# Rework of the pass boundary: first-move norm, projection slot order, FFN schedule, last value tile and shift output bank

A Trainium2 kernel in raw Bass, reviewed for correctness before it was run.

## The reference

~~~python
import numpy as np
import jax
import jax.numpy as jnp
def _softmax(x, axis=-1):
    return jax.nn.softmax(x, axis=axis)
def _gelu(x):
    return jax.nn.gelu(x, approximate=True)
def _silu(x):
    return jax.nn.silu(x)
def _sigmoid(x):
    return jax.nn.sigmoid(x)
def _layernorm(x, axis=-1, eps=1e-05):
    m = jnp.mean(x, axis=axis, keepdims=True)
    v = jnp.var(x, axis=axis, keepdims=True)
    return (x - m) / jnp.sqrt(v + eps)
def _scatter_add(tgt, idx, src, axis=0):
    return tgt.at[idx].add(src)
def _segment_sum(src, seg, n):
    return jax.ops.segment_sum(src, seg, n)
kernel_name = 'mk_prb_d1_jaxref_r8_68d156'
def setup_inputs(seed: int=0):
    np.random.seed(seed)
    _w = jnp.asarray
    def _L0_attn_setup():
        import jax, jax.numpy as jnp
        import numpy as np
        EPS = 1e-06
        def rms(z):
            return z / jnp.sqrt(jnp.mean(z * z, axis=-1, keepdims=True) + EPS)
        def polar_orthogonal(W, iters=12):
            X = W / (jnp.linalg.norm(W) + 1e-08)
            def body(X, _):
                Xn = 1.5 * X - 0.5 * (X @ X.T @ X)
                return (Xn, None)
            X, _ = jax.lax.scan(body, X, None, length=iters)
            return X
        def _reference_tuple_inner(x, Wq, Wv, Wc, identity, W_lh, W_rh):
            B, T, C = x.shape
            O_lh = polar_orthogonal(W_lh)
            O_rh = polar_orthogonal(W_rh)
            q = jnp.einsum('btc,dc->btd', x, Wq)
            v = jnp.einsum('btc,dc->btd', x, Wv)
            def step(h, q_t):
                h_new = rms(h @ O_lh.T + q_t @ O_rh.T)
                return (h_new, h_new)
            h0 = jnp.broadcast_to(identity, (B, C))
            _, qs = jax.lax.scan(step, h0, jnp.swapaxes(q, 0, 1))
            qs = jnp.swapaxes(qs, 0, 1)
            Y = jnp.einsum('btc,dc->btd', qs * v, Wc)
            return (Y, qs)
        key = jax.random.key(seed)
        ks = jax.random.split(key, 8)
        B, T, C = (4, 512, 128)
        s = 1.0 / np.sqrt(C)
        x = jax.random.normal(ks[0], (B, T, C), dtype=jnp.float32)
        Wq = jax.random.normal(ks[1], (C, C), dtype=jnp.float32) * s
        Wv = jax.random.normal(ks[2], (C, C), dtype=jnp.float32) * s
        Wc = jax.random.normal(ks[3], (C, C), dtype=jnp.float32) * s
        identity = jax.random.uniform(ks[4], (C,), dtype=jnp.float32)
        W_lh = jax.random.normal(ks[5], (C, C), dtype=jnp.float32) * s
        W_rh = jax.random.normal(ks[6], (C, C), dtype=jnp.float32) * s
        return {'x': x, 'Wq': Wq, 'Wv': Wv, 'Wc': Wc, 'identity': identity, 'W_lh': W_lh, 'W_rh': W_rh}
    _L0_attn_in = _L0_attn_setup()
    def _L0_ffn_setup():
        import jax, jax.numpy as jnp
        import numpy as np
        INPUT_SIZE = 128
        OUTPUT_SIZE = 128
        key = jax.random.key(seed)
        kx, kt, kp, ktn, kpn = jax.random.split(key, 5)
        x = jax.random.normal(kx, (8, 256, INPUT_SIZE), dtype=jnp.float32)
        theta = jax.random.normal(kt, (INPUT_SIZE, OUTPUT_SIZE), dtype=jnp.float32) * 0.02
        phi = jax.random.normal(kp, (INPUT_SIZE, OUTPUT_SIZE), dtype=jnp.float32) * 0.02
        theta_noise = jax.random.normal(ktn, (INPUT_SIZE, OUTPUT_SIZE), dtype=jnp.float32) * 0.01
        phi_noise = jax.random.normal(kpn, (INPUT_SIZE, OUTPUT_SIZE), dtype=jnp.float32) * 0.01
        return {'x': x, 'theta': theta, 'phi': phi, 'theta_noise': theta_noise, 'phi_noise': phi_noise}
    _L0_ffn_in = _L0_ffn_setup()
    _d = {'L0_attn_x': _L0_attn_in['x'], 'L0_attn_Wq': _L0_attn_in['Wq'], 'L0_attn_Wv': _L0_attn_in['Wv'], 'L0_attn_Wc': _L0_attn_in['Wc'], 'L0_attn_identity': _L0_attn_in['identity'], 'L0_attn_W_lh': _L0_attn_in['W_lh'], 'L0_attn_W_rh': _L0_attn_in['W_rh'], 'L0_ffn_theta': _L0_ffn_in['theta'], 'L0_ffn_phi': _L0_ffn_in['phi'], 'L0_ffn_theta_noise': _L0_ffn_in['theta_noise'], 'L0_ffn_phi_noise': _L0_ffn_in['phi_noise']}
    _x0 = _d['L0_attn_x']
    _d['L0_attn_x'] = jax.random.normal(jax.random.fold_in(jax.random.key(seed), 1), (8, 512, 128), dtype=_x0.dtype)
    del _x0
    return _d
def reference(L0_attn_x, L0_attn_Wq, L0_attn_Wv, L0_attn_Wc, L0_attn_identity, L0_attn_W_lh, L0_attn_W_rh, L0_ffn_theta, L0_ffn_phi, L0_ffn_theta_noise, L0_ffn_phi_noise):
    def _L0_attn_ref(x, Wq, Wv, Wc, identity, W_lh, W_rh):
        import jax, jax.numpy as jnp
        import numpy as np
        EPS = 1e-06
        def rms(z):
            return z / jnp.sqrt(jnp.mean(z * z, axis=-1, keepdims=True) + EPS)
        def polar_orthogonal(W, iters=12):
            X = W / (jnp.linalg.norm(W) + 1e-08)
            def body(X, _):
                Xn = 1.5 * X - 0.5 * (X @ X.T @ X)
                return (Xn, None)
            X, _ = jax.lax.scan(body, X, None, length=iters)
            return X
        def _reference_tuple_inner(x, Wq, Wv, Wc, identity, W_lh, W_rh):
            B, T, C = x.shape
            O_lh = polar_orthogonal(W_lh)
            O_rh = polar_orthogonal(W_rh)
            q = jnp.einsum('btc,dc->btd', x, Wq)
            v = jnp.einsum('btc,dc->btd', x, Wv)
            def step(h, q_t):
                h_new = rms(h @ O_lh.T + q_t @ O_rh.T)
                return (h_new, h_new)
            h0 = jnp.broadcast_to(identity, (B, C))
            _, qs = jax.lax.scan(step, h0, jnp.swapaxes(q, 0, 1))
            qs = jnp.swapaxes(qs, 0, 1)
            Y = jnp.einsum('btc,dc->btd', qs * v, Wc)
            return (Y, qs)
        return _reference_tuple_inner(x, Wq, Wv, Wc, identity, W_lh, W_rh)[0]
    def _L0_ffn_ref(x, theta, phi, theta_noise, phi_noise):
        import jax, jax.numpy as jnp
        import numpy as np
        INPUT_SIZE = 128
        OUTPUT_SIZE = 128
        real = jnp.einsum('bti,io->bto', x, jnp.cos(theta + theta_noise))
        imag = jnp.einsum('bti,io->bto', x, jnp.sin(phi + phi_noise))
        return jnp.sqrt(real * real + imag * imag)
    x = L0_attn_x
    xn = _layernorm(x, axis=-1)
    x = x + _L0_attn_ref(xn, L0_attn_Wq, L0_attn_Wv, L0_attn_Wc, L0_attn_identity, L0_attn_W_lh, L0_attn_W_rh) + _L0_ffn_ref(xn, L0_ffn_theta, L0_ffn_phi, L0_ffn_theta_noise, L0_ffn_phi_noise)
    return x
_drawn_inputs = setup_inputs
def setup_inputs(seed=0):
    import zlib
    import numpy as np
    out = dict(_drawn_inputs(seed))
    spreads = {}
    factors = {'L0_attn_identity': 4.661, 'L0_ffn_theta': 8.0, 'L0_ffn_theta_noise': 8.0}
    for name, (base, spread) in spreads.items():
        noise = np.random.default_rng([zlib.crc32(name.encode()), seed]).standard_normal(out[name].shape)
        drawn = base * np.exp(spread * noise) if base else spread * noise
        out[name] = jnp.asarray(drawn.astype(out[name].dtype))
    for name, factor in factors.items():
        out[name] = (out[name] * factor).astype(out[name].dtype)
    return out
~~~

## The kernel before

This version passed the check below.

Parts that the change does not touch are left out, as marked.

~~~python
from contextlib import ExitStack
import math
import concourse.bass as bass
from concourse import mybir
ALU = mybir.AluOpType
ACT = mybir.ActivationFunctionType
F32 = mybir.dt.float32
BF16 = mybir.dt.bfloat16
I32 = mybir.dt.int32
LN_EPS = 1e-5
RMS_EPS = 1e-6
NORM_EPS = 1e-8
POLAR_ITERS = 12
STEPS = 32
START = 4
TERMS = 8
DECAY = 0.72
START_WEIGHT = 0.36
TOL = 2e-5
TWO_PI_A = 6.28125
TWO_PI_B = 0.0019350051879882812
TWO_PI_C = 2.0 * math.pi - TWO_PI_A - TWO_PI_B
ROUND = 12582912.0
SIN_MAX = 3.1415925
def bass_layer(nc, x, Wq, Wv, Wc, identity, W_lh, W_rh, theta, phi, theta_noise, phi_noise, out):
    B, T, C = x.shape
    P = C
    NCHUNK = T // STEPS
    BANK = 512
    BT = BANK // P
    BATCHES = STEPS // BT
    STORES = (4, 8, 12, 16, 20, 24, 28, 30, 32)
    assert P == 128 and B * NCHUNK == P and START % 2 == 0
    E = P + 1
    PITCH = P + 2
    EPS_COL = math.sqrt(RMS_EPS * C)
    MOVES = [(j, p) for p in range(2) for j in range(0 if p else START, STEPS, 2)]
    LAST = len(MOVES)
    GUESSES = LAST - STEPS // 2
    HOPS = [j % STEPS for j in range(START - TERMS, START, 2)]
    OWN = START // 2
    ORDER = (7, 0, 1, 2, 3, 4, 5, 6)
# ... lines 43 to 45 left out
        return s > 0 and step_of(s) == STEPS - 1
    def bounds_before(s):
        return sum(ends_pass(i) for i in range(s))
    CHECK = bounds_before(LAST)
    PAIRS = [*range(START // 2, STEPS // 2), *range(START // 2)]
    def uz(j):
        return (j // 2) * 4 + (3 if j % 2 else 0)
    def turn_of(j):
        return ORDER.index(j // BT) + 1
    PAIRS_A = {m: (m + 2,) for m in range(14)}
    TILES_A = {0: 4, 2: 5, 4: 6, 6: 7}
    FFN_A = {8: 0, 10: 1, 12: 2, **{m: m - 11 for m in range(GUESSES, GUESSES + 13)}}
    V7_COPIED = 10
    ROWS_AT = (0, 1, 2, 3, 4)
    V_A = {8: (14,), 9: (15,)}
    V_B = {m: m for m in range(14)}
    V_COPIED = {1: (0,), 3: (1,), 5: (2,), 7: (3,), 9: (4,), 11: (5,), 13: (6,)}
    SD_AT = {0: 6, 3: 7}
    assert GUESSES == 14
    ctx = ExitStack()
    with ctx:
        def sb(name, shape, dt=F32):
            return ctx.enter_context(nc.sbuf_tensor(name, shape, dt))
        def sem(name):
            return ctx.enter_context(nc.semaphore(name))
        bank = [ctx.enter_context(nc.psum_tensor(f"bank{i}", [P, BANK], F32)) for i in range(8)]
        X = sb("X", [P, STEPS, C])
        XN = sb("XN", [P, STEPS, C])
        XF = sb("XF", [P, STEPS, C])
        OUT = sb("OUT", [P, STEPS, C])
        XNT = sb("XNT", [P, STEPS * P])
        VT = sb("VT", [P, STEPS * P])
        UZ = sb("UZ", [P, STEPS // 2 * 4, PITCH])
        W = sb("W", [P, PITCH])
        WMID = sb("WMID", [P, PITCH])
        WT = [sb(f"WT{i}", [P, P]) for i in range(2)]
        WTM = [sb(f"WTM{i}", [P, P]) for i in range(2)]
        EDGE = [sb(f"EDGE{i}", [P, B, NCHUNK]) for i in range(2)]
        HOPE = sb("HOPE", [P, B, NCHUNK])
        SUM = [sb(f"SUM{i}", [P, P]) for i in range(2)]
        DIAG = sb("DIAG", [P, P])
        SQE = sb("SQE", [P, PITCH])
        SQM = sb("SQM", [P, PITCH])
        SSE = sb("SSE", [P, 2])
        SSM = sb("SSM", [P, 1])
        SSY = sb("SSY", [P, 1])
        SSU = sb("SSU", [P, STEPS // 2])
        GROWN = sb("GROWN", [P, 1])
        CROSS = sb("CROSS", [P, 1])
        SQU = sb("SQU", [P, PITCH])
        SQY = sb("SQY", [P, P])
        RT = sb("RT", [P, STEPS])
        RINV = sb("RINV", [P, STEPS])
        RTG = sb("RTG", [P, 1])
        RING = sb("RING", [P, 1])
        EINV = sb("EINV", [P, 1])
        EINV2 = sb("EINV2", [P, 1])
        REND = sb("REND", [P, 1])
        RSTART = sb("RSTART", [P, 1])
        SHIFTED = sb("SHIFTED", [P, P])
        E0COL = sb("E0COL", [P, 1])
        PV = sb("PV", [P, 4, P])
        DIFF = sb("DIFF", [P, P])
# ... lines 109 to 111 left out
        SAMES = sb("SAMES", [1, P])
        SAME = sb("SAME", [1, 1])
        FLAG = sb("FLAG", [1, 2], I32)
        STATS = sb("STATS", [P, STEPS, 6])
        MV = sb("MV", [P, STEPS, 2])
        SD = sb("SD", [P, STEPS])
        RSTD = sb("RSTD", [P, STEPS])
        WQ = sb("WQ", [P, P])
        WV = sb("WV", [P, P])
        WC = sb("WC", [P, P])
        WVT = sb("WVT", [P, P])
        WCT = sb("WCT", [P, P])
        MNT = sb("MNT", [P, 3, P])
        MNTD = sb("MNTD", [P, P])
        M = sb("M", [P, P])
        O2T = sb("O2T", [P, P])
        OL = sb("OL", [P, P])
        WP = [sb(f"WP{m}", [P, P]) for m in range(2)]
        PX = [sb(f"PX{m}", [P, P]) for m in range(2)]
        PXT = [[sb(f"PXT{m}_{par}", [P, P]) for m in range(2)] for par in range(2)]
        PP = [sb(f"PP{m}", [P, P]) for m in range(2)]
        SSW = sb("SSW", [P, 2])
        NRM = sb("NRM", [P, 2])
        NRE = sb("NRE", [P, 2])
        NRI = sb("NRI", [P, 2])
        NRH = sb("NRH", [P, 2])
        ROOT_OF_ONE = sb("ROOT_OF_ONE", [P, 2])
        H0 = sb("H0", [P, 1])
        IDENT = sb("IDENT", [P, P])
        IDENT15 = sb("IDENT15", [P, P])
        ONES = sb("ONES", [P, P])
        ONES16 = sb("ONES16", [P, P], BF16)
        EPS_LN = sb("EPS_LN", [P, 1])
        ANG = sb("ANG", [P, 2, P])
        NOISE = sb("NOISE", [P, 2, P])
        TURN = sb("TURN", [P, 2, P])
        CS = sb("CS", [P, 2 * P])
        FSQ = sb("FSQ", [P, 2, 2, 2 * P])
        FS = sb("FS", [P, 2, 2, P])
        FR = sb("FR", [P, 2, 2, P])
        x_view = x.rearrange("b (k j) c -> (b k) j c", j=STEPS)
        out_view = out.rearrange("b (k j) c -> (b k) j c", j=STEPS)
        names = """wp_loaded w_loaded h0_loaded ang_loaded ones_ready consts_ready ident_ready id15_ready
            polar_ss polar_tot polar_nrm polar_inv polar_nre polar_half wp_transposed w_transposed wt_copied
            gram_done pp_done next_done nextt_done px_copied ol_done ol_copied
            stats_done mv_done sd_done rstd_done xn_done xt_done xt_copied
            mt_done mt_copied m_done m_copied o2_done o2_copied nt_done nt_copied ntd_copied g_done
            hop_done hop_copied rows_done uz_done uz_copied v_done v7_done v_copied v7_copied
            ang_sum turn_a turn_b turn_c turn_d cs_done
            ffn_done ffn_sq ffn_sum ffn_root xf_done h0_placed edge_init eps_ready
            shift_placed e0_placed size2_done tol_ready
            pv_done y_done rinv_done out_done diff_done diff2_done same_tot same_row flag_ready stored
            redo_y redo_w redo_ss redo_r redo_t redo_wt redo_pv redo_yo redo_rinv redo_out redo_diag redo_end
            redo_edge edges""".split()
        S = {n: sem(n) for n in names}
# ... lines 167 to 177 left out
        OT = PXT[POLAR_ITERS % 2]
        GRAM, NEXT, NEXTT, PRE = bank[0:2], bank[2:4], bank[4:6], bank[6:8]
        YB, PB, TB = bank[0:3]
        FB, FILL, PJ = bank[5], bank[5], bank[6:8]
        HB, XB = bank[4:6], [*bank[6:8], bank[6], *([bank[3]] * 5)]
        VB = [*([bank[4]] * 7), bank[3]]
        ROWS = TB[:, 0:P]
        TM, SHIFT_OUT = bank[3][:, 0:P], bank[5][:, P:P + 1]
        OUT_BANKS = [bank[i][:, 0:P] for i in (4, 6, 7)]
        def split(ap):
            return ap.rearrange("p (b k) -> p b k", b=B)
        def edge_new(buf):
            return buf[:, :, 1:NCHUNK]
        def edge(buf):
            return buf[:, :, :].rearrange("p b k -> p (b k)")
        def ends(ap):
            return split(ap)[:, :, 0:NCHUNK - 1]
        def tile(j):
            return slice(j * P, (j + 1) * P)
        def stationary(s):
# ... lines 198 to 202 left out
        def _(sp):
            sp.dma_start(WP[0][:, :], W_lh).then_inc(S["wp_loaded"], 16)
            for b in ORDER:
                sp.dma_start(X[:, b * BT:(b + 1) * BT, :], x_view[:, b * BT:(b + 1) * BT, :]).then_inc(x_loaded[b], 16)
                if b == 0:
                    for src, dst in ((Wv, WV), (Wc, WC), (Wq, WQ)):
# ... lines 209 to 242 left out
        def _(pool):
# ... lines 244 to 251 left out
            pool.wait_ge(S["ang_loaded"], 4 * 16)
            pool.tensor_tensor(ANG[:, :, :], ANG[:, :, :], NOISE[:, :, :], ALU.add).then_inc(S["ang_sum"], 1)
            pool.wait_ge(S["ang_sum"], 1)
            pool.tensor_scalar(ANG[:, 0, :], ANG[:, 0, :], math.pi / 2, None, ALU.add).then_inc(S["ang_sum"], 1)
            pool.wait_ge(S["ang_sum"], 2)
            pool.tensor_scalar(TURN[:, :, :], ANG[:, :, :], 0.5 / math.pi, ROUND, ALU.mult,
                               ALU.add).then_inc(S["turn_a"], 1)
            pool.wait_ge(S["turn_a"], 1)
            pool.tensor_scalar(TURN[:, :, :], TURN[:, :, :], ROUND, None, ALU.subtract).then_inc(S["turn_b"], 1)
            def rows_normalised(i):
                pool.wait_ge(S["rstd_done"], i + 1)
                for t in range(ORDER[i] * BT, (ORDER[i] + 1) * BT):
                    pool.tensor_scalar(XN[:, t, :], X[:, t, :], MV[:, t, 0:1], RSTD[:, t:t + 1],
                                       ALU.subtract, ALU.mult).then_inc(S["xn_done"], 1)
            def ffn_sum(f, m):
                pool.wait_ge(S["ffn_sq"], f + 1)
                if m + 2 <= GUESSES:
                    pool.wait_ge(cross_ready, m + 2)
                if f >= 2:
                    pool.wait_ge(S["ffn_root"], f - 1)
                pool.tensor_tensor(FS[:, f % 2, :, :], FSQ[:, f % 2, :, 0:P], FSQ[:, f % 2, :, P:2 * P],
                                   ALU.add).then_inc(S["ffn_sum"], 1)
            def ffn_added(f, m):
                pool.wait_ge(S["ffn_root"], f + 1)
                if m + 2 <= GUESSES:
                    pool.wait_ge(cross_ready, m + 2)
                pool.tensor_tensor(XF[:, 2 * f:2 * f + 2, :], X[:, 2 * f:2 * f + 2, :], FR[:, f % 2, :, :],
                                   ALU.add).then_inc(S["xf_done"], 1)
            for i in range(BATCHES):
                rows_normalised(i)
            for m in range(GUESSES):
                if m - 2 in FFN_A:
                    ffn_added(FFN_A[m - 2], m)
                if m in FFN_A:
                    ffn_sum(FFN_A[m], m)
            pool.wait_ge(wt_ready, GUESSES + 1)
            pool.tensor_tensor(SIZE2[:, :], edge(EDGE[(CHECK + 1) % 2]), edge(EDGE[(CHECK + 1) % 2]),
                               ALU.mult).then_inc(S["size2_done"], 1)
            for j in range(STEPS):
                m = GUESSES + j // 2
                if j // BT < BATCHES - 1:
                    pool.wait_ge(S["v_copied"], j // BT + 1)
                else:
                    pool.wait_ge(S["v7_copied"], 1)
                if j % 2:
                    pool.wait_ge(wt_ready, m + 2)
                    wt = WT[(m + 1) % 2]
                else:
                    pool.wait_ge(wtm_ready, j // 2 + 1)
                    wt = WTM[m % 2]
                if j >= 4:
                    pool.wait_ge(S["y_done"], j - 3)
                pool.tensor_tensor(PV[:, j % 4, :], VT[:, tile(j)], wt[:, :], ALU.mult).then_inc(S["pv_done"], 1)
                if j % 2 and m - 2 in FFN_A:
                    ffn_added(FFN_A[m - 2], m)
                if j % 2 and m in FFN_A:
                    ffn_sum(FFN_A[m], m)
            def again(p, q, odd):
                pool.wait_ge(S["redo_wt"], redone(p, q, odd) + 1)
                pool.tensor_tensor(PV[:, 0, :], VT[:, bass.ds(q * 2 * P + odd * P, P)], WT[0][:, :],
                                   ALU.mult).then_inc(S["redo_pv"], 1)
            further_passes(pool, lambda: None, again, lambda p: None)
        @block.scalar
        def _(act):
# ... lines 316 to 318 left out
            act.wait_ge(S["polar_tot"], 1)
            act.activation(NRM[:, :], PRE[0][:, 0:2], ACT.Sqrt).then_inc(S["polar_nrm"], 1)
            act.wait_ge(S["wp_transposed"], 1)
            for m in range(2):
                act.copy(PXT[0][m][:, :], PRE[1][:, m * P:(m + 1) * P]).then_inc(pxt_copied[m], 1)
            def deviations(i):
                b = ORDER[i]
                act.wait_ge(S["mv_done"], (i + 1) * BT)
                act.activation(SD[:, b * BT:(b + 1) * BT], MV[:, b * BT:(b + 1) * BT, 1:2], ACT.Sqrt,
                               bias=EPS_LN[:, :]).then_inc(S["sd_done"], 1)
            def xt_copied(i):
                b = ORDER[i]
                act.wait_ge(S["xt_done"], i + 1)
                act.copy(XNT[:, b * BANK:(b + 1) * BANK], XB[i][:, :]).then_inc(S["xt_copied"], 1)
            for it in range(POLAR_ITERS - 1):
                if it == 0:
                    act.wait_ge(S["polar_inv"], 1)
                    for m in range(2):
                        act.wait_ge(S["next_done"], m + 1)
                        act.activation(PX[m][:, :], NEXT[m][:, 0:P], ACT.Identity,
                                       scale=NRI[:, m:m + 1]).then_inc(S["px_copied"], 1)
                    for m in range(2):
                        act.wait_ge(S["nextt_done"], m + 1)
                        act.activation(PXT[1][m][:, :], NEXTT[m][:, 0:P], ACT.Identity,
                                       scale=NRI[:, m:m + 1]).then_inc(pxt_copied[m], 1)
                else:
                    for m in range(2):
# ... lines 346 to 371 left out
            def root_of_state(s):
                act.wait_ge(ss_ready, s + 1)
                if not ends_pass(s) or s == LAST:
                    j = step_of(s)
                    act.activation(RT[:, j:j + 1], SSE[:, s % 2:s % 2 + 1], ACT.Sqrt,
                                   scale=1.0 / C).then_inc(r_ready, 1)
                    return
                e = bounds_before(s)
                act.wait_ge(einv_ready, e + 1)
                act.activation(REND[:, :], SSE[:, s % 2:s % 2 + 1], ACT.Sqrt,
                               scale=EINV2[:, 0:1]).then_inc(rend_ready, 1)
                act.wait_ge(S["e0_placed"], 1)
                act.wait_ge(shifted, e + 1)
                act.activation(RSTART[:, :], SHIFT_OUT, ACT.Identity,
                               bias=E0COL[:, 0:1]).then_inc(r_ready, 1)
            def norm_of_state(s):
                if s == 0:
                    act.wait_ge(S["rows_done"], 1)
                    act.activation(SQE[:, 0:P], ROWS, ACT.Square,
                                   accum_out=SSE[:, 0:1]).then_inc(ss_ready, 1)
                else:
                    act.wait_ge(w_ready, s)
                    act.activation(SQE[:, 0:E], W[:, 0:E], ACT.Square,
                                   accum_out=SSE[:, s % 2:s % 2 + 1]).then_inc(ss_ready, 1)
                root_of_state(s)
            def pair_copied(i):
                q = PAIRS[i]
                act.wait_ge(S["uz_done"], i + 1)
                act.wait_ge(S["uz_copied"], i)
                act.copy(UZ[:, uz(2 * q):uz(2 * q) + 4, 0:P],
                         PJ[i % 2][:, :].rearrange("p (a c) -> p a c", a=4)).then_inc(S["uz_copied"], 1)
            def v_copied(b):
                act.wait_ge(S["v_done"], 2 * b + 2)
                act.copy(VT[:, b * BANK:(b + 1) * BANK], VB[b][:, :]).then_inc(S["v_copied"], 1)
            def ffn_squared(f):
                act.wait_ge(S["ffn_done"], f + 1)
                if f >= 2:
                    act.wait_ge(S["ffn_sum"], f - 1)
                act.activation(FSQ[:, f % 2, :, :], FB[:, :].rearrange("p (a c) -> p a c", a=2),
                               ACT.Square).then_inc(S["ffn_sq"], 1)
            def ffn_root(f):
                act.wait_ge(S["ffn_sum"], f + 1)
                if f >= 2:
                    act.wait_ge(S["xf_done"], f - 1)
                act.activation(FR[:, f % 2, :, :], FS[:, f % 2, :, :], ACT.Sqrt).then_inc(S["ffn_root"], 1)
            norm_of_state(0)
            xt_copied(3)
            for m in range(LAST):
                j = MOVES[m][0]
                if m < GUESSES:
                    act.wait_ge(y1_done, m + 1)
                    act.activation(SQY[:, :], YB[:, 0:P], ACT.Square, scale=1.0 / math.sqrt(C),
                                   accum_out=SSY[:, 0:1]).then_inc(ssy_ready, 1)
                    act.wait_ge(ssy_ready, m + 1)
                    act.wait_ge(cross_ready, m + 1)
                    act.activation(RT[:, j:j + 1], SSY[:, 0:1], ACT.Sqrt, bias=CROSS[:, 0:1]).then_inc(rm_ready, 1)
                else:
                    act.wait_ge(mid_ready, m - GUESSES + 1)
                    act.activation(SQM[:, 0:E], WMID[:, 0:E], ACT.Square, accum_out=SSM[:, 0:1]).then_inc(ssm_ready, 1)
                    act.wait_ge(ssm_ready, m - GUESSES + 1)
                    act.activation(RT[:, j:j + 1], SSM[:, 0:1], ACT.Sqrt, scale=1.0 / C).then_inc(rm_ready, 1)
                if m + 1 < len(PAIRS):
                    pair_copied(m + 1)
                if m - 2 in FFN_A:
                    ffn_root(FFN_A[m - 2])
                norm_of_state(m + 1)
                if m in TILES_A:
                    xt_copied(TILES_A[m])
                if m in FFN_A:
                    ffn_squared(FFN_A[m])
                for b in V_COPIED.get(m, ()):
                    v_copied(b)
                if m in SD_AT:
                    deviations(SD_AT[m])
            def again(p, q, odd):
                act.wait_ge(S["redo_w"], redone(p, q, odd) + 1)
                act.activation(SQE[:, 0:E], W[:, 0:E], ACT.Square, accum_out=SSE[:, 0:1]).then_inc(S["redo_ss"], 1)
                act.wait_ge(S["redo_ss"], redone(p, q, odd) + 1)
                act.activation(RTG[:, :], SSE[:, 0:1], ACT.Sqrt, scale=1.0 / C).then_inc(S["redo_r"], 1)
            further_passes(act, lambda: None, again, lambda p: None)
        @block.vector
        def _(dve):
# ... lines 454 to 457 left out
            for b in (YB, PB):
                dve.memset(b[:, P:E], 0.0).then_inc(S["eps_ready"], 1)
            dve.memset(UZ[:, :, P:E], EPS_COL).then_inc(S["eps_ready"], 1)
            for buf in (*EDGE, HOPE):
                dve.memset(buf[:, :, 0:1], 0.0).then_inc(S["edge_init"], 1)
            dve.wait_ge(S["ident_ready"], 2)
            dve.tensor_scalar(IDENT15[:, :], IDENT[:, :], 1.5, None, ALU.mult).then_inc(S["id15_ready"], 1)
            dve.memset(SHIFTED[:, :], 0.0).then_inc(S["shift_placed"], 1)
            dve.wait_ge(S["shift_placed"], 1)
            dve.tensor_copy(split(SHIFTED[:, :])[:, :, 1:NCHUNK], ends(IDENT[:, :])).then_inc(S["shift_placed"], 1)
            dve.tensor_reduce(E0COL[:, :], split(IDENT[:, :])[:, :, 0], mybir.AxisListType.X,
                              ALU.add).then_inc(S["e0_placed"], 1)
            dve.wait_ge(S["wp_loaded"], 2 * 16)
            for m in range(2):
                dve.tensor_tensor_reduce(out=PP[m][:, :], in0=WP[m][:, :], in1=WP[m][:, :], scale=1.0, scalar=0.0,
                                         op0=ALU.mult, op1=ALU.add,
                                         accum_out=SSW[:, m:m + 1]).then_inc(S["polar_ss"], 1)
            dve.wait_ge(S["polar_nrm"], 1)
            dve.tensor_scalar(NRE[:, :], NRM[:, :], NORM_EPS, None, ALU.add).then_inc(S["polar_nre"], 1)
            dve.wait_ge(S["polar_nre"], 1)
            dve.reciprocal(NRI[:, :], NRE[:, :]).then_inc(S["polar_inv"], 1)
            dve.wait_ge(S["polar_inv"], 1)
            dve.scalar_tensor_tensor(out=NRH[:, :], in0=NRI[:, :], scalar=-0.5, in1=NRI[:, :], op0=ALU.mult,
                                     op1=ALU.mult).then_inc(S["polar_half"], 1)
            def turns_off(n, part):
                dve.wait_ge(S["turn_b"], 1)
                if n:
                    dve.wait_ge(S["turn_c"], n)
                dve.scalar_tensor_tensor(out=ANG[:, :, :], in0=TURN[:, :, :], scalar=-part, in1=ANG[:, :, :],
                                         op0=ALU.mult, op1=ALU.add).then_inc(S["turn_c"], 1)
            def angles_clipped():
                dve.wait_ge(S["turn_c"], 3)
# ... lines 490 to 551 left out
            for h in range(len(HOPS) - 1):
# ... lines 553 to 557 left out
                else:
                    dve.tensor_scalar(SUM[h % 2][:, :], HB[h % 2][:, 0:P], DECAY * DECAY, None,
                                      ALU.mult).then_inc(S["hop_copied"], 1)
                if h == 0:
                    row_mean_var(5)
# ... lines 563 to 579 left out
            def transposed(s):
                if s == 0:
                    dve.wait_ge(S["hop_done"], len(HOPS))
                    dve.tensor_copy(WT[0][:, :], HB[(len(HOPS) - 1) % 2][:, 0:P]).then_inc(wt_ready, 1)
                    return
# ... lines 585 to 592 left out
            def end_prepared(s):
# ... lines 594 to 597 left out
                dve.wait_ge(einv_ready, bounds_before(s + 1) + 1)
                dve.tensor_scalar(DIAG[:, :], IDENT[:, :], EINV[:, 0:1], None, ALU.mult).then_inc(diag_ready, 1)
            def mid(m, j):
                dve.wait_ge(S["eps_ready"], 3)
                dve.wait_ge(S["uz_copied"], min(m, len(PAIRS) - 1) + 1)
                dve.wait_ge(r_ready, m + 1)
                dve.wait_ge(y1_done, m + 1)
                dve.scalar_tensor_tensor(out=WMID[:, 0:E], in0=UZ[:, uz(j), 0:E], scalar=norm_of(m),
                                         in1=YB[:, 0:E], op0=ALU.mult, op1=ALU.add).then_inc(mid_ready, 1)
            def grown(m, j):
                dve.wait_ge(ss_ready, m + 1)
                dve.wait_ge(ssu_ready, m + 1)
                dve.tensor_scalar(GROWN[:, :], SSU[:, j // 2:j // 2 + 1], SSE[:, m % 2:m % 2 + 1], 1.0 / C,
                                  ALU.mult, ALU.mult).then_inc(grown_ready, 1)
            def cross(m, j):
                dve.wait_ge(S["uz_copied"], m + 1)
                dve.wait_ge(r_ready, m + 1)
                dve.wait_ge(grown_ready, m + 1)
                if m == 0:
                    dve.wait_ge(S["rows_done"], 1)
                dve.tensor_tensor_reduce(out=SQM[:, 0:P], in0=W[:, 0:P] if m else ROWS, in1=UZ[:, uz(j) + 2, 0:P],
                                         scale=norm_of(m), scalar=GROWN[:, 0:1], op0=ALU.mult, op1=ALU.add,
                                         accum_out=CROSS[:, 0:1]).then_inc(cross_ready, 1)
            def entry_squared(m, j):
                dve.wait_ge(S["eps_ready"], 3)
                dve.wait_ge(S["uz_copied"], m + 1)
                dve.tensor_tensor_reduce(out=SQU[:, 0:E], in0=UZ[:, uz(j), 0:E], in1=UZ[:, uz(j), 0:E],
                                         scale=1.0 / C, scalar=0.0, op0=ALU.mult, op1=ALU.add,
                                         accum_out=SSU[:, j // 2:j // 2 + 1]).then_inc(ssu_ready, 1)
            def second(m, j):
                dve.wait_ge(y2_done, m + 1)
                dve.scalar_tensor_tensor(out=PB[:, 0:P], in0=UZ[:, uz(j) + 1, 0:P], scalar=norm_of(m),
                                         in1=PB[:, 0:P], op0=ALU.mult, op1=ALU.add).then_inc(pre_ready, 1)
            def end(m, j):
                dve.wait_ge(pre_ready, m + 1)
                dve.wait_ge(rm_ready, m + 1)
                dve.scalar_tensor_tensor(out=W[:, 0:E], in0=UZ[:, uz(j + 1), 0:E], scalar=RT[:, j:j + 1],
                                         in1=PB[:, 0:E], op0=ALU.mult, op1=ALU.add).then_inc(w_ready, 1)
            def mid_transposed(m, j):
                dve.wait_ge(tm_done, j // 2 + 1)
                if j >= 4:
                    dve.wait_ge(S["pv_done"], j - 3)
                dve.tensor_copy(WTM[m % 2][:, :], TM).then_inc(wtm_ready, 1)
            def inverses(m, j):
                dve.wait_ge(rm_ready, m + 1)
                dve.wait_ge(r_ready, m + 2)
                dve.reciprocal(RINV[:, j:j + 2], RT[:, j:j + 2]).then_inc(S["rinv_done"], 1)
            def written(j):
                dve.wait_ge(S["xf_done"], j // 2 + 1)
                dve.wait_ge(S["rinv_done"], j // 2 + 1)
                dve.wait_ge(S["y_done"], j + 1)
                dve.scalar_tensor_tensor(out=OUT[:, j, :], in0=OUT_BANKS[j % 3], scalar=RINV[:, j:j + 1],
                                         in1=XF[:, j, :], op0=ALU.mult, op1=ALU.add).then_inc(S["out_done"], 1)
            transposed(0)
            dve.wait_ge(S["uz_done"], 1)
            dve.tensor_copy(UZ[:, uz(2 * PAIRS[0]):uz(2 * PAIRS[0]) + 4, 0:P],
                            PJ[0][:, :].rearrange("p (a c) -> p a c", a=4)).then_inc(S["uz_copied"], 1)
            for m in range(GUESSES):
                j = MOVES[m][0]
                if m == 0 or m - 1 in ROWS_AT:
                    entry_squared(m, j)
                grown(m, j)
                cross(m, j)
                if ends_pass(m + 1):
                    end_prepared(m)
                second(m, j)
                end(m, j)
                if m in ROWS_AT:
                    rows_prepared(m)
                elif m + 1 < GUESSES:
                    entry_squared(m + 1, j + 2)
                if m == V7_COPIED:
                    dve.wait_ge(S["v7_done"], 2)
                    dve.tensor_copy(VT[:, (BATCHES - 1) * BANK:], VB[BATCHES - 1][:, :]).then_inc(S["v7_copied"], 1)
                transposed(m + 1)
            for m in range(GUESSES, LAST):
                j = MOVES[m][0]
                mid(m, j)
                second(m, j)
                mid_transposed(m, j)
                end(m, j)
                if j:
# ... lines 680 to 682 left out
                else:
# ... lines 684 to 687 left out
                    dve.tensor_scalar(DIAG[:, :], IDENT[:, :], RINV[:, STEPS - 3:STEPS - 2], None,
                                      ALU.mult).then_inc(diag_ready, 1)
                inverses(m, j)
                written(j)
# ... lines 692 to 697 left out
            dve.wait_ge(S["diff_done"], 1)
            dve.tensor_tensor(DIFF2[:, :], DIFF[:, :], DIFF[:, :], ALU.mult).then_inc(S["diff2_done"], 1)
            dve.wait_ge(S["same_tot"], 1)
            dve.tensor_scalar(SAMES[:, :], YB[0:1, 0:P], 0.0, None, ALU.is_le, ALU.add,
                              accum_out=SAME[:, :]).then_inc(S["same_row"], 1)
            dve.wait_ge(S["same_row"], 1)
            dve.tensor_scalar(FLAG[:, 0:1], SAME[:, :], P - 0.5, None, ALU.is_lt).then_inc(S["flag_ready"], 1)
            dve.wait_ge(S["stored"], 16 * len(STORES))
            def end_normalised(n, inverse):
                dve.tensor_scalar(DIAG[:, :], IDENT[:, :], inverse, None, ALU.mult).then_inc(S["redo_diag"], 1)
                dve.wait_ge(S["redo_end"], n)
                dve.tensor_copy(edge_new(EDGE[CHECK % 2]), ends(TB[:, 0:P])).then_inc(S["redo_edge"], 1)
# ... lines 710 to 716 left out
            def again(p, q, odd):
                dve.wait_ge(S["redo_y"], redone(p, q, odd) + 1)
                dve.scalar_tensor_tensor(out=one_row(W[:, 0:E]), in0=uz_row(q, odd), scalar=RTG[:, 0:1],
                                         in1=one_row(YB[:, 0:E]), op0=ALU.mult, op1=ALU.add).then_inc(S["redo_w"], 1)
                dve.wait_ge(S["redo_t"], redone(p, q, odd) + 1)
                dve.tensor_copy(WT[0][:, :], TB[:, 0:P]).then_inc(S["redo_wt"], 1)
# ... lines 723 to 730 left out
        def _(pe):
# ... lines 732 to 812 left out
            def entered(h):
# ... lines 814 to 817 left out
                if h >= 2:
                    pe.wait_ge(S["hop_copied"], h - 1)
                pe.matmul(HB[h % 2][:, 0:P], MNT[:, 0, :], XNT[:, tile(t + 1)], start=True, stop=False)
                if h == 0:
                    pe.wait_ge(S["ntd_copied"], 1)
                last = pe.matmul(HB[h % 2][:, 0:P], MNTD[:, :], XNT[:, tile(t)], start=False, stop=h == 0)
                if h == 0:
                    last.then_inc(S["hop_done"], 1)
            def hopped(h):
                pe.wait_ge(S["o2_copied"], 1)
                pe.wait_ge(S["hop_copied"], h)
                pe.matmul(HB[h % 2][:, 0:P], O2T[:, :], summed(h), start=False, stop=True).then_inc(S["hop_done"], 1)
            def transposed(s):
                pe.wait_ge(w_ready, s)
                if ends_pass(s) and s < LAST:
                    e = bounds_before(s)
                    pe.wait_ge(diag_ready, e + 1)
                    pe.matmul(TB[:, 0:P], W[:, 0:P], DIAG[:, :], start=True, stop=True).then_inc(t_done, 1)
                    pe.wait_ge(S["shift_placed"], 2)
                    pe.wait_ge(rend_ready, e + 1)
                    pe.matmul(SHIFT_OUT, SHIFTED[:, :], REND[:, :], start=True, stop=True).then_inc(shifted, 1)
                else:
                    pe.transpose(TB[:, 0:P], W[:, 0:P], IDENT[:, :]).then_inc(t_done, 1)
            def pair(i):
                q = PAIRS[i]
                pe.wait_ge(S["xt_copied"], turn_of(2 * q))
                if i >= 2:
                    pe.wait_ge(S["uz_copied"], i - 1)
                pe.wait_ge(S["nt_copied"], 2)
                b = PJ[i % 2]
                pe.matmul(b[:, 0:3 * P], XNT[:, tile(2 * q)], MNT[:, :, :].rearrange("p a c -> p (a c)"),
                          start=True, stop=True)
                pe.matmul(b[:, 3 * P:4 * P], XNT[:, tile(2 * q + 1)], MNT[:, 0, :], start=True,
                          stop=True).then_inc(S["uz_done"], 1)
            def ffn(f):
                if f == 0:
                    pe.wait_ge(S["cs_done"], 1)
                else:
                    pe.wait_ge(S["ffn_sq"], f)
# ... lines 857 to 860 left out
            def values(i):
                b, half = divmod(i, 2)
                if 1 <= b < BATCHES - 1:
                    pe.wait_ge(S["v_copied"], b)
                pe.matmul(VB[b][:, half * 2 * P:(half + 1) * 2 * P], WVT[:, :],
                          XNT[:, i * 2 * P:(i + 1) * 2 * P], start=True,
                          stop=True).then_inc(S["v_done"] if b < BATCHES - 1 else S["v7_done"], 1)
            def projected(j):
                if j == 0:
                    pe.wait_ge(S["uz_copied"], len(PAIRS))
                    pe.wait_ge(S["v_copied"], BATCHES - 1)
                pe.wait_ge(S["v7_copied"], 1)
                if j >= 3:
                    pe.wait_ge(S["out_done"], j - 2)
                pe.wait_ge(S["pv_done"], j + 1)
                pe.matmul(OUT_BANKS[j % 3], PV[:, j % 4, :], WCT[:, :], start=True,
                          stop=True).then_inc(S["y_done"], 1)
# ... lines 878 to 886 left out
            hopped(3)
            pe.matmul(ROWS, summed(3), O2T[:, :], start=False, stop=True).then_inc(S["rows_done"], 1)
            pair(0)
            transpose_tiles(3)
            for m in range(LAST):
# ... lines 892 to 905 left out
                if m >= GUESSES:
                    if j:
                        projected(j - 1)
                        if m not in FFN_A:
                            fill(3)
                    else:
                        warmed(12)
                    pe.wait_ge(mid_ready, m - GUESSES + 1)
                    pe.transpose(TM, WMID[:, 0:P], IDENT[:, :]).then_inc(tm_done, 1)
                    if m in FFN_A:
                        ffn(FFN_A[m])
                    else:
                        fill(3)
                transposed(m + 1)
                if m in V_B:
                    values(V_B[m])
                if m == GUESSES - 1:
                    warmed(6)
                if m >= GUESSES:
                    projected(j)
                    if m not in FFN_A:
                        fill(4)
            projected(STEPS - 1)
            pe.wait_ge(wt_ready, LAST + 1)
            pe.wait_ge(diag_ready, CHECK + 1)
            pe.matmul(TB[:, 0:P], W[:, 0:P], DIAG[:, :], start=True, stop=True).then_inc(t_done, 1)
            pe.wait_ge(S["size2_done"], 1)
# ... lines 933 to 950 left out
_INS = ['L0_attn_x', 'L0_attn_Wq', 'L0_attn_Wv', 'L0_attn_Wc', 'L0_attn_identity', 'L0_attn_W_lh', 'L0_attn_W_rh',
        'L0_ffn_theta', 'L0_ffn_phi', 'L0_ffn_theta_noise', 'L0_ffn_phi_noise']
_OUTS = [((8, 512, 128), 'float32')]
def kernel(**inputs):
# ... lines 955 to 960 left out
    for name in _INS:
        a = _np.ascontiguousarray(inputs[name])
        arrays[f"in_{name}_dram"] = a
        args.append(nc.dram_tensor(f"in_{name}_dram", a.shape, _mybir.dt.from_np(a.dtype), kind="ExternalInput").ap())
    for i, (shape, dtype) in enumerate(_OUTS):
        dt = _mybir.dt.from_np(_np.dtype(dtype))
        args.append(nc.dram_tensor(f"out_{i}_dram", shape, dt, kind="ExternalOutput").ap())
# ... lines 968 to 971 left out
~~~

## The change

The first guess move takes its mid-state norm directly from `WMID`, so pair 0 needs neither its cross projection nor its entry square before the chain starts. The FFN pieces become one regular run, f = 0..15 at m = 12..27. Their root and add come one move after the square instead of two. Value tile 6 is copied by the vector engine after the guess loop under its own semaphore, and `SHIFT_OUT` moves to bank 6 so that bank 5 is free for the FFN around the pass boundary.

~~~diff
--- before.py
+++ after.py
@@ -48,19 +48,19 @@
         return sum(ends_pass(i) for i in range(s))
     CHECK = bounds_before(LAST)
     PAIRS = [*range(START // 2, STEPS // 2), *range(START // 2)]
     def uz(j):
-        return (j // 2) * 4 + (3 if j % 2 else 0)
+        return (j // 2) * 4 + (2 if j % 2 else 0)
     def turn_of(j):
         return ORDER.index(j // BT) + 1
     PAIRS_A = {m: (m + 2,) for m in range(14)}
     TILES_A = {0: 4, 2: 5, 4: 6, 6: 7}
-    FFN_A = {8: 0, 10: 1, 12: 2, **{m: m - 11 for m in range(GUESSES, GUESSES + 13)}}
+    FFN_A = {m: m - 12 for m in range(GUESSES - 2, GUESSES + 14)}
     V7_COPIED = 10
     ROWS_AT = (0, 1, 2, 3, 4)
-    V_A = {8: (14,), 9: (15,)}
-    V_B = {m: m for m in range(14)}
-    V_COPIED = {1: (0,), 3: (1,), 5: (2,), 7: (3,), 9: (4,), 11: (5,), 13: (6,)}
+    V_A = {8: (14,), 9: (15,), 13: (13,)}
+    V_B = {m: m for m in range(13)}
+    V_COPIED = {1: (0,), 3: (1,), 5: (2,), 7: (3,), 9: (4,), 11: (5,)}
     SD_AT = {0: 6, 3: 7}
     assert GUESSES == 14
     ctx = ExitStack()
     with ctx:
@@ -155,9 +155,9 @@
             polar_ss polar_tot polar_nrm polar_inv polar_nre polar_half wp_transposed w_transposed wt_copied
             gram_done pp_done next_done nextt_done px_copied ol_done ol_copied
             stats_done mv_done sd_done rstd_done xn_done xt_done xt_copied
             mt_done mt_copied m_done m_copied o2_done o2_copied nt_done nt_copied ntd_copied g_done
-            hop_done hop_copied rows_done uz_done uz_copied v_done v7_done v_copied v7_copied
+            hop_done hop_copied rows_done uz_done uz_copied v_done v7_done v_copied v6_copied v7_copied
             ang_sum turn_a turn_b turn_c turn_d cs_done
             ffn_done ffn_sq ffn_sum ffn_root xf_done h0_placed edge_init eps_ready
             shift_placed e0_placed size2_done tol_ready
             pv_done y_done rinv_done out_done diff_done diff2_done same_tot same_row flag_ready stored
@@ -181,9 +181,9 @@
         FB, FILL, PJ = bank[5], bank[5], bank[6:8]
         HB, XB = bank[4:6], [*bank[6:8], bank[6], *([bank[3]] * 5)]
         VB = [*([bank[4]] * 7), bank[3]]
         ROWS = TB[:, 0:P]
-        TM, SHIFT_OUT = bank[3][:, 0:P], bank[5][:, P:P + 1]
+        TM, SHIFT_OUT = bank[3][:, 0:P], bank[6][:, P:P + 1]
         OUT_BANKS = [bank[i][:, 0:P] for i in (4, 6, 7)]
         def split(ap):
             return ap.rearrange("p (b k) -> p b k", b=B)
         def edge_new(buf):
@@ -264,36 +264,32 @@
                     pool.tensor_scalar(XN[:, t, :], X[:, t, :], MV[:, t, 0:1], RSTD[:, t:t + 1],
                                        ALU.subtract, ALU.mult).then_inc(S["xn_done"], 1)
             def ffn_sum(f, m):
                 pool.wait_ge(S["ffn_sq"], f + 1)
-                if m + 2 <= GUESSES:
-                    pool.wait_ge(cross_ready, m + 2)
+                if m < GUESSES:
+                    pool.wait_ge(diag_ready, 1)
                 if f >= 2:
                     pool.wait_ge(S["ffn_root"], f - 1)
                 pool.tensor_tensor(FS[:, f % 2, :, :], FSQ[:, f % 2, :, 0:P], FSQ[:, f % 2, :, P:2 * P],
                                    ALU.add).then_inc(S["ffn_sum"], 1)
             def ffn_added(f, m):
                 pool.wait_ge(S["ffn_root"], f + 1)
-                if m + 2 <= GUESSES:
-                    pool.wait_ge(cross_ready, m + 2)
                 pool.tensor_tensor(XF[:, 2 * f:2 * f + 2, :], X[:, 2 * f:2 * f + 2, :], FR[:, f % 2, :, :],
                                    ALU.add).then_inc(S["xf_done"], 1)
             for i in range(BATCHES):
                 rows_normalised(i)
             for m in range(GUESSES):
-                if m - 2 in FFN_A:
-                    ffn_added(FFN_A[m - 2], m)
                 if m in FFN_A:
                     ffn_sum(FFN_A[m], m)
             pool.wait_ge(wt_ready, GUESSES + 1)
             pool.tensor_tensor(SIZE2[:, :], edge(EDGE[(CHECK + 1) % 2]), edge(EDGE[(CHECK + 1) % 2]),
                                ALU.mult).then_inc(S["size2_done"], 1)
             for j in range(STEPS):
                 m = GUESSES + j // 2
-                if j // BT < BATCHES - 1:
+                if j // BT < BATCHES - 2:
                     pool.wait_ge(S["v_copied"], j // BT + 1)
                 else:
-                    pool.wait_ge(S["v7_copied"], 1)
+                    pool.wait_ge(S["v6_copied"] if j // BT == BATCHES - 2 else S["v7_copied"], 1)
                 if j % 2:
                     pool.wait_ge(wt_ready, m + 2)
                     wt = WT[(m + 1) % 2]
                 else:
@@ -301,10 +297,10 @@
                     wt = WTM[m % 2]
                 if j >= 4:
                     pool.wait_ge(S["y_done"], j - 3)
                 pool.tensor_tensor(PV[:, j % 4, :], VT[:, tile(j)], wt[:, :], ALU.mult).then_inc(S["pv_done"], 1)
-                if j % 2 and m - 2 in FFN_A:
-                    ffn_added(FFN_A[m - 2], m)
+                if j % 2 and m - 1 in FFN_A:
+                    ffn_added(FFN_A[m - 1], m)
                 if j % 2 and m in FFN_A:
                     ffn_sum(FFN_A[m], m)
             def again(p, q, odd):
                 pool.wait_ge(S["redo_wt"], redone(p, q, odd) + 1)
@@ -417,25 +413,28 @@
             norm_of_state(0)
             xt_copied(3)
             for m in range(LAST):
                 j = MOVES[m][0]
-                if m < GUESSES:
+                if m == 0:
+                    act.wait_ge(ssm_ready, 1)
+                    act.activation(RT[:, j:j + 1], SSM[:, 0:1], ACT.Sqrt, scale=1.0 / C).then_inc(rm_ready, 1)
+                elif m < GUESSES:
                     act.wait_ge(y1_done, m + 1)
                     act.activation(SQY[:, :], YB[:, 0:P], ACT.Square, scale=1.0 / math.sqrt(C),
                                    accum_out=SSY[:, 0:1]).then_inc(ssy_ready, 1)
-                    act.wait_ge(ssy_ready, m + 1)
-                    act.wait_ge(cross_ready, m + 1)
+                    act.wait_ge(ssy_ready, m)
+                    act.wait_ge(cross_ready, m)
                     act.activation(RT[:, j:j + 1], SSY[:, 0:1], ACT.Sqrt, bias=CROSS[:, 0:1]).then_inc(rm_ready, 1)
                 else:
-                    act.wait_ge(mid_ready, m - GUESSES + 1)
+                    act.wait_ge(mid_ready, m - GUESSES + 2)
                     act.activation(SQM[:, 0:E], WMID[:, 0:E], ACT.Square, accum_out=SSM[:, 0:1]).then_inc(ssm_ready, 1)
-                    act.wait_ge(ssm_ready, m - GUESSES + 1)
+                    act.wait_ge(ssm_ready, m - GUESSES + 2)
                     act.activation(RT[:, j:j + 1], SSM[:, 0:1], ACT.Sqrt, scale=1.0 / C).then_inc(rm_ready, 1)
                 if m + 1 < len(PAIRS):
                     pair_copied(m + 1)
-                if m - 2 in FFN_A:
-                    ffn_root(FFN_A[m - 2])
                 norm_of_state(m + 1)
+                if m - 1 in FFN_A:
+                    ffn_root(FFN_A[m - 1])
                 if m in TILES_A:
                     xt_copied(TILES_A[m])
                 if m in FFN_A:
                     ffn_squared(FFN_A[m])
@@ -605,20 +604,23 @@
                 dve.scalar_tensor_tensor(out=WMID[:, 0:E], in0=UZ[:, uz(j), 0:E], scalar=norm_of(m),
                                          in1=YB[:, 0:E], op0=ALU.mult, op1=ALU.add).then_inc(mid_ready, 1)
             def grown(m, j):
                 dve.wait_ge(ss_ready, m + 1)
-                dve.wait_ge(ssu_ready, m + 1)
+                dve.wait_ge(ssu_ready, m)
                 dve.tensor_scalar(GROWN[:, :], SSU[:, j // 2:j // 2 + 1], SSE[:, m % 2:m % 2 + 1], 1.0 / C,
                                   ALU.mult, ALU.mult).then_inc(grown_ready, 1)
             def cross(m, j):
                 dve.wait_ge(S["uz_copied"], m + 1)
                 dve.wait_ge(r_ready, m + 1)
-                dve.wait_ge(grown_ready, m + 1)
-                if m == 0:
-                    dve.wait_ge(S["rows_done"], 1)
-                dve.tensor_tensor_reduce(out=SQM[:, 0:P], in0=W[:, 0:P] if m else ROWS, in1=UZ[:, uz(j) + 2, 0:P],
+                dve.wait_ge(grown_ready, m)
+                dve.tensor_tensor_reduce(out=SQM[:, 0:P], in0=W[:, 0:P], in1=UZ[:, uz(j) + 3, 0:P],
                                          scale=norm_of(m), scalar=GROWN[:, 0:1], op0=ALU.mult, op1=ALU.add,
                                          accum_out=CROSS[:, 0:1]).then_inc(cross_ready, 1)
+            def mid_norm(m):
+                dve.wait_ge(mid_ready, 1)
+                dve.tensor_tensor_reduce(out=SQM[:, 0:E], in0=WMID[:, 0:E], in1=WMID[:, 0:E], scale=1.0,
+                                         scalar=0.0, op0=ALU.mult, op1=ALU.add,
+                                         accum_out=SSM[:, 0:1]).then_inc(ssm_ready, 1)
             def entry_squared(m, j):
                 dve.wait_ge(S["eps_ready"], 3)
                 dve.wait_ge(S["uz_copied"], m + 1)
                 dve.tensor_tensor_reduce(out=SQU[:, 0:E], in0=UZ[:, uz(j), 0:E], in1=UZ[:, uz(j), 0:E],
@@ -649,16 +651,20 @@
                 dve.scalar_tensor_tensor(out=OUT[:, j, :], in0=OUT_BANKS[j % 3], scalar=RINV[:, j:j + 1],
                                          in1=XF[:, j, :], op0=ALU.mult, op1=ALU.add).then_inc(S["out_done"], 1)
             transposed(0)
             dve.wait_ge(S["uz_done"], 1)
-            dve.tensor_copy(UZ[:, uz(2 * PAIRS[0]):uz(2 * PAIRS[0]) + 4, 0:P],
-                            PJ[0][:, :].rearrange("p (a c) -> p a c", a=4)).then_inc(S["uz_copied"], 1)
+            dve.tensor_copy(UZ[:, uz(2 * PAIRS[0]):uz(2 * PAIRS[0]) + 3, 0:P],
+                            PJ[0][:, 0:3 * P].rearrange("p (a c) -> p a c", a=3)).then_inc(S["uz_copied"], 1)
             for m in range(GUESSES):
                 j = MOVES[m][0]
-                if m == 0 or m - 1 in ROWS_AT:
-                    entry_squared(m, j)
-                grown(m, j)
-                cross(m, j)
+                if m == 0:
+                    mid(m, j)
+                    mid_norm(m)
+                else:
+                    if m - 1 in ROWS_AT:
+                        entry_squared(m, j)
+                    grown(m, j)
+                    cross(m, j)
                 if ends_pass(m + 1):
                     end_prepared(m)
                 second(m, j)
                 end(m, j)
@@ -669,8 +675,10 @@
                 if m == V7_COPIED:
                     dve.wait_ge(S["v7_done"], 2)
                     dve.tensor_copy(VT[:, (BATCHES - 1) * BANK:], VB[BATCHES - 1][:, :]).then_inc(S["v7_copied"], 1)
                 transposed(m + 1)
+            dve.wait_ge(S["v_done"], 14)
+            dve.tensor_copy(VT[:, 6 * BANK:7 * BANK], VB[6][:, :]).then_inc(S["v6_copied"], 1)
             for m in range(GUESSES, LAST):
                 j = MOVES[m][0]
                 mid(m, j)
                 second(m, j)
@@ -834,8 +842,9 @@
                     pe.wait_ge(diag_ready, e + 1)
                     pe.matmul(TB[:, 0:P], W[:, 0:P], DIAG[:, :], start=True, stop=True).then_inc(t_done, 1)
                     pe.wait_ge(S["shift_placed"], 2)
                     pe.wait_ge(rend_ready, e + 1)
+                    pe.wait_ge(S["uz_copied"], 15)
                     pe.matmul(SHIFT_OUT, SHIFTED[:, :], REND[:, :], start=True, stop=True).then_inc(shifted, 1)
                 else:
                     pe.transpose(TB[:, 0:P], W[:, 0:P], IDENT[:, :]).then_inc(t_done, 1)
             def pair(i):
@@ -844,11 +853,13 @@
                 if i >= 2:
                     pe.wait_ge(S["uz_copied"], i - 1)
                 pe.wait_ge(S["nt_copied"], 2)
                 b = PJ[i % 2]
-                pe.matmul(b[:, 0:3 * P], XNT[:, tile(2 * q)], MNT[:, :, :].rearrange("p a c -> p (a c)"),
+                pe.matmul(b[:, 0:2 * P], XNT[:, tile(2 * q)], MNT[:, 0:2, :].rearrange("p a c -> p (a c)"),
                           start=True, stop=True)
-                pe.matmul(b[:, 3 * P:4 * P], XNT[:, tile(2 * q + 1)], MNT[:, 0, :], start=True,
+                if i:
+                    pe.matmul(b[:, 3 * P:4 * P], XNT[:, tile(2 * q)], MNT[:, 2, :], start=True, stop=True)
+                pe.matmul(b[:, 2 * P:3 * P], XNT[:, tile(2 * q + 1)], MNT[:, 0, :], start=True,
                           stop=True).then_inc(S["uz_done"], 1)
             def ffn(f):
                 if f == 0:
                     pe.wait_ge(S["cs_done"], 1)
@@ -867,9 +878,9 @@
                           stop=True).then_inc(S["v_done"] if b < BATCHES - 1 else S["v7_done"], 1)
             def projected(j):
                 if j == 0:
                     pe.wait_ge(S["uz_copied"], len(PAIRS))
-                    pe.wait_ge(S["v_copied"], BATCHES - 1)
+                    pe.wait_ge(S["v6_copied"], 1)
                 pe.wait_ge(S["v7_copied"], 1)
                 if j >= 3:
                     pe.wait_ge(S["out_done"], j - 2)
                 pe.wait_ge(S["pv_done"], j + 1)
@@ -909,19 +920,17 @@
                         if m not in FFN_A:
                             fill(3)
                     else:
                         warmed(12)
-                    pe.wait_ge(mid_ready, m - GUESSES + 1)
+                    pe.wait_ge(mid_ready, m - GUESSES + 2)
                     pe.transpose(TM, WMID[:, 0:P], IDENT[:, :]).then_inc(tm_done, 1)
                     if m in FFN_A:
                         ffn(FFN_A[m])
                     else:
                         fill(3)
                 transposed(m + 1)
                 if m in V_B:
                     values(V_B[m])
-                if m == GUESSES - 1:
-                    warmed(6)
                 if m >= GUESSES:
                     projected(j)
                     if m not in FFN_A:
                         fill(4)
~~~

## The check

The check is the build for the chip, then a run in the instruction-level simulator with its race detector on. The run must end, and the outputs must be finite and agree with the reference within bounds. The ways it can end:

A. it passes
B. a data race: two accesses to the same memory (SBUF, PSUM or DRAM) that nothing orders, a PSUM bank conflict among them
C. a semaphore race: a wait that different increments can meet, or an increment or clear that is not ordered with a wait and can change what the wait sees
D. deadlock or hang: instructions wait on each other for ever, whether the build finds the cycle, the simulator stops, or the run times out
E. NaN or inf turns up in an output or on the way
F. wrong values: finite, but they differ from the reference by more than the check allows
G. a read of memory that was never written or still holds another tile's data, or an access out of bounds
H. the build refuses the kernel: no space, an operand or instruction that the hardware rules do not allow, or a check of the builder such as low-precision accumulation
I. the chip stops the program with an error

## The review, before the run

Constants: 14 guess moves (m = 0..13, j = 4..30), 16 second-pass moves (m = 14..29, j = 0..30), `LAST` = 30, 16 pairs.

**FFN schedule (least trusted).** The new `FFN_A` maps m = 12..27 to f = 0..15.
- PE and ACT: the visible `ffn` and `ffn_squared` calls are keyed on `m in FFN_A`. The PE call for m < 14 is in omitted lines.
- ACT: `ffn_root(FFN_A[m - 1])` runs for m = 13..28, giving f = 0..15. Complete.
- Pool `ffn_sum`: m = 12, 13 in the guess loop gives f = 0, 1, and the j loop gives f = 2..15. Complete.
- Pool `ffn_added`: the guess loop lost its call. The only one left is `if j % 2 and m - 1 in FFN_A` in the j loop, where m starts at `GUESSES` = 14. Its first argument is therefore `FFN_A[13]` = 1 and its last is `FFN_A[27]` = 15. f = 0 would need m = 13, which this loop never reaches.

So `xf_done` rises 15 times, not 16, and `XF[:, 0:2, :]` is never written. In the old schedule, m − 2 = 8 and 10 were caught in the guess loop and 12 at m = 14, so all 16 adds ran.

Two consequences follow.
- `written(j)` waits `xf_done >= j // 2 + 1`. For j = 30 and 31 that is 16, which never arrives. The vector engine stops there, the stores waiting on the last outputs never issue, and the run cannot end.
- Earlier, `written(0)` is released by the add of f = 1 and reads `XF[:, 0, :]`, which still holds the NaN fill. `OUT` steps 0 and 1 become NaN, which a check on intermediate values could report first.

ACT does not stall sooner. `ffn_root(f)` waits `xf_done >= f - 1`, and the adds of f = 1..f−1 supply exactly that many.

**First move.**
- `mid(0)` waits `eps_ready`, `uz_copied`, `r_ready` and `y1_done`. `mid_norm` waits `mid_ready` 1, and ACT waits `ssm_ready` 1. The later waits on `mid_ready` and `ssm_ready` moved to `m - GUESSES + 2`. Safe.
- `entry_squared`, `grown` and `cross` now run for m = 1..13. The waits on `ssu_ready`, `grown_ready`, `cross_ready` and `ssy_ready` at m match those counts. Safe.
- The value is the same `sqrt(sum/C)` with the epsilon column, so the numerics are unchanged.

**UZ slots.** Odd entries are in slot 2 and cross in slot 3. `pair`, `cross` and `end` agree. Pair 0 fills and copies three slots, and no visible code reads its fourth. `uz_row` is not shown and matters only if further passes run.

**Value tile 6.** `values(12)` and `values(13)` wait `v_copied >= 6`, supplied by tiles 0..5. `v_done` reaches 14 before the vector copy. Pool and `projected(0)` wait `v6_copied`, so bank 4 is free before `OUT_BANKS[0]` is written. Safe.

**SHIFT_OUT in bank 6.** The new `pe.wait_ge(S["uz_copied"], 15)` covers pair 14, the last user of bank 6; pair 15 uses bank 7. ACT copies pair 14 at m = 13 before the norm that yields `rend_ready`, so there is no cycle. ACT's `RSTART` read precedes `projected(1)` through `r_ready`, `mid` and the `wt_ready` chain. Safe.

**Bank 5.** `ffn(1)` waits `ffn_sq >= 1`. ACT squares f = 1 late, after `RSTART`, while PE may reach `warmed(12)` at m = 14. If `warmed` writes bank 5, nothing visible orders the two. The old `warmed(6)` after the bank 5 shift suggests that it writes another bank, because the Trainium skill's "PSUM — Partial Sum Buffer" page says two engines must not access one bank and quadrant together. Some doubt remains.

**Pool gate.** `diag_ready >= 1` comes from `end_prepared(13)`, which does not wait on Pool. No cycle.

The missing sixteenth increment is certain. What is uncertain is whether the NaN from `XF` is reported before the hang.

A 2%, B 7%, C 1%, D 49%, E 26%, F 2%, G 11%, H 1%, I 1%
Forecast: D

## The result

The version read memory that it had not written, or went out of bounds.

~~~text
RuntimeError: Attempt to read data for sbuf tensor XF (id: 8) accessed memory that's uninitialized
~~~

## The repair

A later version passed the same check. Against the failing version:

~~~diff
--- before.py
+++ after.py
@@ -292,18 +292,20 @@
                 if j % 2:
                     pool.wait_ge(wt_ready, m + 2)
                     wt = WT[(m + 1) % 2]
                 else:
                     pool.wait_ge(wtm_ready, j // 2 + 1)
                     wt = WTM[m % 2]
                 if j >= 4:
                     pool.wait_ge(S["y_done"], j - 3)
                 pool.tensor_tensor(PV[:, j % 4, :], VT[:, tile(j)], wt[:, :], ALU.mult).then_inc(S["pv_done"], 1)
+                if j == 0:
+                    ffn_added(0, m)
                 if j % 2 and m - 1 in FFN_A:
                     ffn_added(FFN_A[m - 1], m)
                 if j % 2 and m in FFN_A:
                     ffn_sum(FFN_A[m], m)
             def again(p, q, odd):
                 pool.wait_ge(S["redo_wt"], redone(p, q, odd) + 1)
                 pool.tensor_tensor(PV[:, 0, :], VT[:, bass.ds(q * 2 * P + odd * P, P)], WT[0][:, :],
                                    ALU.mult).then_inc(S["redo_pv"], 1)
             further_passes(pool, lambda: None, again, lambda p: None)
~~~

## Why

The cause is one missing call to `ffn_added`. The change makes `FFN_A` the run m = 12..27 for f = 0..15 and moves the add from two moves after the square to one. It also deletes the guess loop's call:

`if m - 2 in FFN_A:` / `ffn_added(FFN_A[m - 2], m)`

The only calls left are in Pool's j loop, under `if j % 2 and m - 1 in FFN_A`. There m is `GUESSES + j // 2`, so it starts at 14 and the first lookup is `FFN_A[13]` = 1. The add of f = 0 would need m = 13, which lies in the guess loop. `ffn_added(0, ...)` is therefore never issued, and `XF[:, 0:2, :]` is never written. In the old schedule the guess loop caught f = 0 at m = 10 and f = 1 at m = 12.

The other parts of the pipeline still handle f = 0. `ffn_sum(0)` runs at m = 12, and `ffn_root(0)` runs on ACT at m = 13. Only the add that consumes `FR` and writes `XF` is gone.

The semaphore does not protect the read, because `xf_done` counts adds and does not name them. `written(0)` is called in the vector engine's trip m = 14 and waits `xf_done >= 0 // 2 + 1` = 1. Pool's first add, f = 1 after the product of j = 1, supplies that 1. It has written steps 2 and 3. `written(0)` then takes `in1=XF[:, j, :]` with j = 0, which nobody has written. The simulator refuses the read, and the message names `XF`.

A second consequence lay further on. The fifteen adds f = 1..15 bring `xf_done` to 15, while `written(30)` and `written(31)` wait for 16. That wait would never be met. It belongs to m = 29, the last trip, and the run stopped on the `XF` read instead.

The repair adds two lines to Pool's j loop:

`if j == 0:` / `ffn_added(0, m)`

The call stands after the product for j = 0 and before j = 1 adds f = 1, so the adds again run in order 0..15. The value 1 now means that steps 0 and 1 are in place, and the count reaches 16. The call waits `ffn_root >= 1`, which ACT meets at m = 13. This is a cure: it supplies the missing data, and with it the missing increment. The printed repair contains nothing else.

The rest of the change stands unaltered in the version that passed. That covers the norm of the first move, the new UZ slot order, value tile 6 and its `v6_copied`, `SHIFT_OUT` in bank 6 and the new bank 5 order. None of them caused this failure. The dropped `cross_ready` waits are not restored either.

The message gives no instruction and no index. That `written(0)` made the read follows from the code: `written` is the visible reader of `XF`, its call for j = 0 comes first, and steps 0 and 1 are the ones that no add writes. The vector engine's `transposed(m + 1)` in the second pass is in lines left out. It must precede `written(0)` for f = 1's add to release that wait, and the read having happened is consistent with this order.

## On a chip

Yes. By the code, `written(0)` and `written(1)` would add whatever bytes lay in `XF` to `OUT`, giving wrong values at the first two steps of every 32-step chunk unless those bytes happened to be the right ones. The wait for 16 on `xf_done` would then never be met, and the Trainium skill's "Debugging Trainium Hangs" page lists an unsatisfiable semaphore wait as a cause of a hang; no run on a chip is shown.

## The review in hindsight

The review found the cause exactly but chose another letter. The step that found it was evaluating the lookup at the loop's first trip: "Its first argument is therefore `FFN_A[13]` = 1". From there it derived the unwritten `XF[:, 0:2, :]` and the fifteen increments correctly.

The slip is in choosing between the two consequences. The review wrote "Earlier, `written(0)` is released by the add of f = 1 and reads `XF[:, 0, :]`, which still holds the NaN fill", and then forecast the hang at j = 30 and 31. By its own order the read comes at m = 14 and the blocked wait at m = 29. It took the read to go through and deliver NaN, naming as uncertain whether that NaN would be reported before the hang, and gave G 11%. The region had no writer at all, so the read itself was the first thing a check could refuse, fifteen trips before the wait.

The doubt about `warmed(12)` and bank 5 was stated as a doubt. The repaired version passed with that part unchanged.

## What to carry to other kernels

When a software pipeline's offset or range changes, list for every stage the set of pieces it handles, and evaluate each lookup at the first and last trip of every loop that contains it. A piece whose stages fall on two sides of a loop boundary is easily dropped. A counting semaphore does not say which piece is done: if the first producer is missing, the next one's increment releases the first consumer onto unwritten data, and the final wait comes up one short. When one omission has several consequences, order them by trip; here the read of unwritten memory came before the hang.
